# A change to a kernel

A Trainium2 kernel in raw Bass. Each change is traced through the code before it is run; then its result is given, and at the end why.

## The inputs

The reference program's inputs, by name, type and shape:

~~~text
L0_attn_x: float32 [4, 1024, 256]
L0_attn_W_DQ: float32 [256, 64]
L0_attn_W_UQ: float32 [64, 256]
L0_attn_W_QR: float32 [64, 128]
L0_attn_W_DKV: float32 [256, 64]
L0_attn_W_UK: float32 [64, 256]
L0_attn_W_UV: float32 [64, 256]
L0_attn_W_KR: float32 [256, 8]
L0_attn_W_O: float32 [256, 256]
L0_ffn_Wg: float32 [256, 8]
L0_ffn_W1: float32 [8, 256, 512]
L0_ffn_b1: float32 [8, 512]
L0_ffn_W2: float32 [8, 512, 256]
L0_ffn_b2: float32 [8, 256]
~~~

## The kernel

This version passes the check below. Parts that the changes do not touch are left out, as marked.

~~~python
from contextlib import ExitStack
import concourse.bass as bass
import numpy as np
from concourse import mybir
ALU = mybir.AluOpType
ACT = mybir.ActivationFunctionType
AX = mybir.AxisListType
F32 = mybir.dt.float32
F32R = mybir.dt.float32r
I32 = mybir.dt.int32
U32 = mybir.dt.uint32
P = 128
B, S, D = 4, 1024, 256
HEADS, DH, DR, LAT = 16, 16, 8, 64
QUAD = 32
GROUPS = HEADS // 4
TILES = S // P
CHUNK = 512
CHUNKS = S // CHUNK
DT = D // P
QUARTER = S // 4
FIRST_CONSTS = 3
# ... lines 23 to 29 stand in the diff
EPS = 1e-5
SCALE = float(DH + DR) ** -0.5
CLIP = 80.0
EXP_LO = float(np.exp(-CLIP * SCALE))
EXP_HI = float(np.exp(CLIP * SCALE))
# ... lines 35 to 42 stand in the diff
         for kt in range(4 * c + 4) for hp in range(2)]
NU = len(UNITS)
PER_G = NU // GROUPS
C0 = 8
LAG = 6
S_SLOTS, P_SLOTS = 2, LAG + 2
# ... lines 49 to 53 left out
MASKS_BEFORE = [sum(is_diag(v) for v in range(u)) for u in range(NU + 1)]
N_MASK = MASKS_BEFORE[NU]
PLAN = dict(proj=[1, 3, 5, 6], ot=[9, 15], at=[10, 13, 18, 20],
            wo=[11, 14, 19, 21], x1t=[10, 11, 14, 16],
            lg=[12, 13, 17, 18], x_t=[19, 20, 21, 23], rk=[10],
            c_t=[14, 18], kr=[19, 20, 23], v=[10, 11, 12, 13])
# ... lines 60 to 62 left out
def misc_jobs(proj):
    jobs = {}
    def place(kind, group, positions, first=0):
        for n, i in enumerate(positions):
            assert group * PER_G + i not in jobs
            jobs[group * PER_G + i] = (kind, n + first)
    for g in range(GROUPS):
# ... lines 70 to 72 left out
    for kind, g in (("at", 0), ("wo", 0), ("x1t", 1), ("lg", 1), ("x_t", 1), ("rk", 2), ("c_t", 2), ("kr", 2),
# ... lines 74 to 76 left out
def misc_turns(jobs):
    assert len(jobs) % 2 == 0
# ... lines 79 to 84 left out
JOBS = {"proj": 16, "ot": 8, "at": 4, "wo": 4, "x1t": 4, "lg": 4, "rk": 1, "x_t": 4, "c_t": 2,
# ... lines 86 to 101 left out
class Tally:
# ... lines 103 to 111 left out
    def leave(self, iterations):
        assert self.n - self.at == self.per, f"{self.n - self.at} steps in the loop"
        self.n, self.reg = self.at + iterations * self.per, None
def layer(nc, x, w_dq, w_uq, w_qr, w_dkv, w_uk, w_uv, w_kr, w_o, wg, w1, b1, w2, b2,
          c_ident, c_sel, c_rope, c_rope_q, c_tri, c_iota, out, dbg=None):
    ctx = ExitStack()
    with ctx:
        def sem(name):
            return ctx.enter_context(nc.semaphore(name))
        psum_scope = ExitStack()
        def psum(name, shape, where=None):
            return (where or psum_scope).enter_context(nc.psum_tensor(name, shape, F32))
        x1_d = dbg[0] if dbg else nc.dram_tensor("x1_scratch", (TOKENS, D), F32).ap()
        xs_d = dbg[1] if dbg else nc.dram_tensor("expert_in_scratch", (SPARE + P, ROW), F32).ap()
        ys_d = nc.dram_tensor("expert_out_scratch", (DUMMY + TOPK * TOKENS, D), F32).ap()
        keep = ctx
        def sb(name, shape, dt=F32, where=None):
            return (where or keep).enter_context(nc.sbuf_tensor(name, shape, dt))
        ident = sb("ident", [P, P])
        iota = sb("iota", [P, MOE_TILES + 1])
        lane = iota[:, MOE_TILES:MOE_TILES + 1]
        load = sb("load", [P, TILES + 1, E])
        gate_all = sb("gate_all", [P, B, TOPK, TILES])
        table = sb("table", [P, 2, MOE_TILES], I32)
        tile_expert = sb("tile_expert", [P, MOE_TILES])
        tail_row = sb("tail_row", [P, E], I32)
        with ExitStack() as operands:
# ... lines 139 to 147 stand in the diff
        s_later = sem("later_constants_loaded")
        s_xin = [sem(f"x_loaded{i}") for i in range(2)]
        s_stack = [sem(f"stack_loaded{i}") for i in range(2)]
        s_z = sem("z_loaded")
        s_x1st = sem("x1_stored")
        s_scat = sem("x1_scattered")
# ... lines 154 to 158 left out
        s_qk = sem("scores_ready")
# ... lines 160 to 164 left out
        ready = {k: sem(f"{k}_in_psum") for k in JOBS}
        taken = {k: sem(f"{k}_taken") for k in JOBS}
        s_hi, s_lo = sem("high_parts_ready"), sem("low_parts_ready")
# ... lines 168 to 175 left out
        s_zero_rows, s_spare = sem("zero_rows_ready"), sem("spare_rows_zeroed")
        s_w = sem("expert_weights_loaded")
        tails_ready, tables_ready = sem("tail_rows_ready"), sem("tile_tables_ready")
        tails_zero = sem("region_tails_zeroed")
        c_tab = sem("table_chain")
        c_main, c_late, c_pool = sem("dve_chain"), sem("dve_chain_late"), sem("pool_chain")
        attn_scope = ExitStack()
        A = attn_scope
        wdown = sb("wdown", [P, DT, P], where=A)
        wup = sb("wup", [P, 2, 2, GROUPS, 4, QUAD], F32R, where=A)
        wkr = sb("wkr", [P, DT, QUAD], where=A)
        wuv = sb("wuv", [P, 2, D], F32R, where=A)
        wo = sb("wo", [P, DT, D], where=A)
        wgate = sb("wgate", [P, DT, E], where=A)
        sel = sb("sel", [P, 4, P], where=A)
        tri = sb("tri", [P, 2, P], where=A)
        rope = sb("rope", [P, S], where=A)
        rope_q = sb("rope_q", [P, QUARTER], where=A)
        x_in = sb("x_in", [P, 2, 2, D], where=A)
        cq_t = sb("cq_t", [P, S], F32R, where=A)
        ckv_t = sb("ckv_t", [P, S], F32R, where=A)
        c_low = sb("c_low", [P, 2, CHUNK], F32R, where=A)
        kr_part = sb("kr_part", [P, QUARTER], where=A)
        kr = sb("kr", [P, S], where=A)
        full = sb("full", [P, 2, CHUNK], where=A)
        v_new = sb("v_new", [P, TILES, 4 * DH], where=A)
        v_aug = sb("v_aug", [P, TILES, HEADS, DH + 1], where=A)
        p_sb = sb("p_sb", [P, P_SLOTS, 2, CHUNK], where=A)
        up_whole = p_sb[:, 0].rearrange("p a (g j q) -> p a g j q", g=GROUPS, j=4)
        uv_whole = p_sb[:, 1, 0, 0:D]
        o_t = sb("o_t", [P, 2, CHUNK], where=A)
        recip = sb("recip", [P, 4, 4], where=A)
        attn = sb("attn", [P, TILES, D], where=A)
        attn_t = sb("attn_t", [P, 2, DT, 2 * P], where=A)
        z = sb("z", [P, TILES, ROW], where=A)
# ... lines 211 to 215 left out
        NT = MOE_TILES
        EXPERT, READ = range(2)
        cmp = piece(0, NT, E)
        over = piece(NT * E, E, TOKENS // P)
        tile_u, tile_r, t128 = (piece(NT * E + E * TOKENS // P + i * NT, NT) for i in range(3))
        n_tiles, ends, row_shift = (piece(NT * E + E * TOKENS // P + 3 * NT + i * E, E) for i in range(3))
# ... lines 222 to 253 left out
        with nc.Block() as block:
            @block.sync
            def _(sp):
# ... lines 257 to 268 left out
                def x_in_load(b, m):
                    sp.wait_ge(ready["x_t"], b * 4 + m - 1)
                    sp.nop(nofuse=True)
                    sp.dma_start(x_in[:, m % 2], x_tiles[b * 4 + m]).then_inc(s_xin[m % 2], 16)
                def stack(b, g):
                    sp.wait_ge(s_lo, (b * GROUPS + g + 1) * 4)
                    sp.nop(nofuse=True)
                    if not (isinstance(b, int) and b * GROUPS + g < 2):
                        sp.wait_ge(s_qk, (b * GROUPS + g - 1) * PER_G)
                    for j in range(4):
                        for r in range(4):
                            q_part, k_part = r // 2, 2 + r % 2
                            sp.dma_start(stacks[QUAD * r:QUAD * (r + 1), g % 2, j].bitcast(F32),
                                         home[QUAD * j:QUAD * (j + 1), q_part:k_part + 1:k_part - q_part, :].bitcast(F32)
                                         ).then_inc(s_stack[j // 2], 16)
# ... lines 284 to 290 left out
                def body(b, late, nxt):
# ... lines 292 to 307 left out
                    if late:
                        sp.wait_ge(s_x1, 8 * b)
                        sp.nop(nofuse=True)
# ... lines 311 to 335 left out
                assert n == FIRST_CONSTS + PROLOGUE_CONSTS + LATER_CONSTS
                stack_latents(0, 1)
                stack(0, 0)
                body(0, False, True)
                with sp.Fori(1, B - 1) as b:
                    body(b, True, True)
                body(B - 1, True, False)
                sp.wait_ge(s_x1st, 16 * (B - 1))
# ... lines 344 to 356 stand in the diff
                sp.wait_ge(s_x1, 8 * B)
                sp.dma_start(x1_batch[B - 1], z[:, :, 0:D]).then_inc(s_x1st, 16)
                sp.wait_ge(s_zero_rows, 1)
                sp.dma_start(xs_d[SPARE:SPARE + P, :], zero_rows).then_inc(s_spare, 16)
                sp.wait_ge(tails_ready, 1)
                for e in range(E):
                    row = sp.value_load(tail_row[0:1, e:e + 1], min_val=0, max_val=SPARE - P)
                    sp.dma_start(xs_d[bass.ds(row, P), :], zero_rows).then_inc(tails_zero, 16)
                sp.wait_ge(tails_zero, 16 * E)
                sp.wait_ge(s_spare, 16)
                sp.wait_ge(s_w, 16 * WEIGHT_LOADS)
# ... lines 368 to 370 left out
            def _(pe):
                last = {}
                def job(kind, n, b, sequence=None):
                    misc = bank_for(kind, n, sequence)
                    key = -1 - sequence if isinstance(sequence, int) else sequence.index((kind, n)) % (2 * S_SLOTS)
# ... lines 376 to 378 left out
                    if kind == "x_t":
                        pe.wait_ge(s_xin[n % 2], (b * 2 + n // 2 + 1) * 16)
                        for dt in range(DT):
                            for t in range(2):
                                mm = nc.tensor.transpose(misc[:, (dt * 2 + t) * P:(dt * 2 + t + 1) * P],
                                                         x_in[:, n % 2, t, dt * P:(dt + 1) * P], ident[:])
                    elif kind == "c_t":
                        pe.wait_ge(taken["x_t"], b * 4 + 2 * n + 2)
                        for dt in range(DT):
                            mm = nc.tensor.matmul(misc, wdown[:, dt, :], x_t[:, dt, n * CHUNK:(n + 1) * CHUNK],
                                                  start=dt == 0, stop=dt == DT - 1)
                    elif kind == "kr" and n == 0:
                        pe.wait_ge(taken["x_t"], b * 4 + 4)
                        for j in range(4):
                            for dt in range(DT):
                                mm = nc.tensor.matmul(misc[QUAD * j:QUAD * (j + 1), 0:QUARTER], wkr[:, dt, :],
                                                      x_t[:, dt, j * QUARTER:(j + 1) * QUARTER],
                                                      start=dt == 0, stop=dt == DT - 1)
                    elif kind == "kr":
                        pe.wait_ge(taken["kr"], b * 3 + 1)
                        for i in range(2):
                            mm = nc.tensor.matmul(misc[:, i * QUARTER:(i + 1) * QUARTER],
                                                  sel[:, 2 * (n - 1) + i, :], kr_part[:], start=True, stop=True)
                    elif kind == "v":
                        pe.wait_ge(s_cst[n // 2], (b + 1) * 32)
                        for t in range(2):
                            kt = 2 * n + t
                            for half in range(2):
                                mm = nc.tensor.matmul(misc[:, t * D:(t + 1) * D], ckv_t[:, kt * P:(kt + 1) * P],
                                                      wuv[:, half, :], start=half == 0, stop=half == 1)
                    elif kind == "proj":
                        g, c, is_k = n // 4, (n % 4) // 2, n % 2
                        pe.wait_ge(s_cst[c], (b + 1) * 32)
                        for half in range(2):
                            mm = nc.tensor.matmul(misc, wup[:, is_k, half, g].rearrange("p j d -> p (j d)"),
                                                  (ckv_t if is_k else cq_t)[:, c * CHUNK:(c + 1) * CHUNK],
                                                  start=half == 0, stop=half == 1)
                    elif kind == "ot":
                        pe.wait_ge(s_acc, b * 8 + n + 1)
                        for i in range(4):
                            mm = nc.tensor.transpose(misc[:, i * P:(i + 1) * P],
                                                     o_t[:, n % 2, i * P:(i + 1) * P], ident[:])
                    elif kind == "at":
                        pe.wait_ge(taken["ot"], b * 8 + (7 if n < 2 else 8))
                        for dt in range(DT):
                            for t in range(2):
                                mm = nc.tensor.transpose(misc[:, (dt * 2 + t) * P:(dt * 2 + t + 1) * P],
                                                         attn[:, 2 * n + t, dt * P:(dt + 1) * P], ident[:])
                    elif kind == "wo":
                        pe.wait_ge(taken["at"], b * 4 + n + 1)
                        for t in range(2):
                            for dt in range(DT):
                                mm = nc.tensor.matmul(misc[:, t * D:(t + 1) * D],
                                                      attn_t[:, n % 2, dt, t * P:(t + 1) * P], wo[:, dt, :],
                                                      start=dt == 0, stop=dt == DT - 1)
                    elif kind == "x1t":
                        pe.wait_ge(s_x1, b * 8 + 2 * n + 2)
                        for dt in range(DT):
                            for t in range(2):
                                mm = nc.tensor.transpose(misc[:, (dt * 2 + t) * P:(dt * 2 + t + 1) * P],
                                                         z[:, 2 * n + t, dt * P:(dt + 1) * P], ident[:])
                    elif kind == "lg":
                        pe.wait_ge(taken["x1t"], b * 4 + n + 1)
                        for t in range(2):
                            for dt in range(DT):
                                mm = nc.tensor.matmul(misc[:, t * E:(t + 1) * E],
                                                      attn_t[:, n % 2, dt, t * P:(t + 1) * P], wgate[:, dt, :],
                                                      start=dt == 0, stop=dt == DT - 1)
                    elif kind == "rk":
# ... lines 448 to 450 left out
                        for a in range(2):
                            mm = nc.tensor.matmul(misc[:, a * tn * E:(a + 1) * tn * E], tri[:, a, :],
                                                  hots[:, span(h), :].rearrange("p t e -> p (t e)"),
                                                  start=True, stop=True)
                    mm.then_inc(ready[kind], 1)
                def qk(b, u):
                    g, c, kt, hp = UNITS[u]
                    o = offset_in_chunk(c, kt)
                    if u % PER_G < 2:
                        pe.wait_ge(s_stack[hp], (b * GROUPS + g + 1) * STACK_DMAS * 16)
                    if not (isinstance(b, int) and b == 0 and u < S_SLOTS):
                        pe.wait_ge(s_exp, b * NU + u - S_SLOTS + 1)
                    for a in range(2):
                        j = 2 * hp + a
                        mm = nc.tensor.matmul(scores[:, u % S_SLOTS, a, o:CHUNK],
# ... lines 466 to 468 left out
                    mm.then_inc(s_qk, 1)
                def pv(b, u):
# ... lines 471 to 480 left out
                    else:
                        pe.wait_ge(s_clip, b * NU + u + 2)
                    for j in range(4):
                        mm = nc.tensor.matmul(acc[QUAD * j:QUAD * j + DH + 1, (2 * g + c) % 2, o:CHUNK],
# ... lines 485 to 487 left out
                    mm.then_inc(s_pv, 1)
# ... lines 489 to 537 left out
                pe.wait_ge(s_exp, B * NU)
# ... lines 539 to 544 left out
            def _(act):
                def exp(b, u):
                    _, c, kt, _ = UNITS[u]
                    o = offset_in_chunk(c, kt)
                    act.wait_ge(s_qk, b * NU + u + 1)
                    if not (isinstance(b, int) and b == 0 and u < P_SLOTS):
                        act.wait_ge(s_pv, b * (NU // 2) + (u - P_SLOTS) // 2 + 1)
                    nc.scalar.activation(p_sb[:, u % P_SLOTS, :, o:CHUNK], scores[:, u % S_SLOTS, :, o:CHUNK],
                                         ACT.Exp, scale=SCALE).then_inc(s_exp, 1)
                def evac(kind, n, b, sequence=None):
                    act.wait_ge(ready[kind], b * JOBS[kind] + n + 1)
                    misc = bank_for(kind, n, sequence)
                    m2 = misc.rearrange("p (a n) -> p a n", a=2)
                    if kind == "x_t":
                        if not (isinstance(b, int) and b == 0):
                            act.wait_ge(ready["kr"], b * 3)
                        to = x_t[:, :, n * 2 * P:(n + 1) * 2 * P]
                    elif kind == "c_t":
                        if not (isinstance(b, int) and b == 0):
                            act.wait_ge(ready["proj"], b * 16)
                            act.wait_ge(ready["v"], b * 4)
                        for to, rows in ((cq_t, slice(0, LAT)), (ckv_t, slice(LAT, P))):
                            nc.scalar.copy(to[rows, n * CHUNK:(n + 1) * CHUNK], misc[rows]).then_inc(s_chi, 1)
                        return
                    elif kind == "v":
                        if not (isinstance(b, int) and b == 0):
                            act.wait_ge(s_vcopy, b)
                            act.wait_ge(s_pv, (b - 1) * (NU // 2) + (GROUPS - 1) * PER_G // 2)
# ... lines 573 to 576 left out
                    elif kind == "at":
                        if n >= 2:
                            act.wait_ge(ready["wo"], b * 4 + n - 1)
                        else:
                            act.wait_ge(ready["ot"], b * 8 + 7)
                        to = attn_t[:, n % 2, :, :]
                    elif kind == "x1t":
                        if n >= 2:
                            act.wait_ge(ready["lg"], b * 4 + n - 1)
                        to = attn_t[:, n % 2, :, :]
                    nc.scalar.copy(to, m2).then_inc(taken[kind], 1)
                def acc_out(b, n):
                    units = PER_G * (n // 2) + (C0 if n % 2 == 0 else PER_G)
                    act.wait_ge(s_pv, (b * NU + units) // 2 if isinstance(b, int) else b * (NU // 2) + units // 2)
                    if not (isinstance(b, int) and b == 0 and n < 2):
                        act.wait_ge(ready["ot"], b * 8 + n - 1)
# ... lines 593 to 632 left out
            def _(dve):
                main, late_t = Tally(), Tally()
                def evac(kind, n, b, sequence=None):
                    dve.wait_ge(ready[kind], b * JOBS[kind] + n + 1)
# ... lines 637 to 649 left out
                    elif kind == "kr":
                        nc.vector.tensor_copy(kr[:, (n - 1) * CHUNK:n * CHUNK], misc).then_inc(taken[kind], 1)
                    elif kind == "proj":
# ... lines 653 to 656 left out
                        if is_k:
                            dve.wait_ge(taken["kr"], b * 3 + c + 2)
                            nc.vector.tensor_tensor(full[:, 1, :], misc, kr[:, cs], ALU.add).then_inc(taken[kind], 1)
                        else:
                            nc.vector.tensor_tensor(full[:, 0, :], misc, rope[:, cs], ALU.mult).then_inc(taken[kind], 1)
                        if n % 4 == 0 and not (isinstance(b, int) and b * 4 + g == 0):
                            for i in range(2):
                                dve.wait_ge(s_stack[i], (b * GROUPS + g) * STACK_DMAS * 16)
                        dve.wait_ge(taken[kind], b * 16 + n + 1)
                        nc.vector.tensor_copy(home[:, 2 * is_k, cs], full[:, is_k, :]).then_inc(s_hi, 1)
                    elif kind == "ot":
                        g, c = n // 2, n % 2
                        m4 = misc.rearrange("p (i j r) -> p i j r", i=4, j=4)
                        if not (isinstance(b, int) and b == 0):
                            dve.wait_ge(ready["at"], (b - 1) * 4 + 2 * c + 2)
# ... lines 672 to 677 left out
                    elif kind == "wo":
                        dve.wait_ge(s_z, (b + 1) * 16)
                        zz = z[:, 2 * n:2 * n + 2, 0:D]
                        nc.vector.tensor_tensor(zz, m2, zz, ALU.add).then_inc(taken[kind], 1)
# ... lines 682 to 701 left out
                def largest(b, h=None):
                    ts, tiles = span(h), tiles_of(h)
                    dve.wait_ge(taken["lg"], part(b, h, 4))
                    if not (isinstance(b, int) and b == 0):
                        dve.wait_ge(s_eexp, b)
                        dve.wait_ge(ready["rk"], b)
# ... lines 708 to 717 left out
                def experts_of(b, h=None, before=0):
# ... lines 719 to 730 left out
                    nc.vector.tensor_tensor(hots[:, ts], hot[:, 0, ts], hot[:, 1, ts], ALU.add).then_inc(s_hot, 1)
# ... lines 732 to 766 left out
                def clip(b, u):
                    _, c, kt, _ = UNITS[u]
                    o = offset_in_chunk(c, kt)
                    dve.wait_ge(s_exp, b * NU + u + 1)
                    pp = p_sb[:, u % P_SLOTS, :, o:CHUNK]
                    nc.vector.tensor_scalar(pp, pp, EXP_LO, EXP_HI, ALU.max, ALU.min).then_inc(s_clip, 1)
                def v_place(b):
                    if not (isinstance(b, int) and b == 0):
                        dve.wait_ge(s_pv, b * (NU // 2))
# ... lines 776 to 819 left out
                def tables():
# ... lines 821 to 827 left out
                    nc.vector.tensor_tensor(tail_row[:], counts, row_shift, ALU.add).then_inc(tails_ready, 1)
# ... lines 829 to 854 left out
                    nc.vector.tensor_tensor(table[:, READ, :], tile_r, t128, ALU.subtract).then_inc(tables_ready, 1)
# ... lines 856 to 865 left out
                up = up_whole.rearrange("p a g j q -> p a (g j q)")
                nc.vector.tensor_copy(wup[:, :, 0].rearrange("p a g j q -> p a (g j q)"), up).then_inc(c_main, 1)
# ... lines 868 to 881 left out
                nc.vector.tensor_scalar(token[:].rearrange("p t o -> p (t o)"), iota[:, 0:TILES], float(P),
                                        float(DUMMY + TOKENS - S), ALU.mult, ALU.add).then_inc(c_main, 1)
                dve.wait_ge(c_main, main.next())
                nc.vector.tensor_scalar(token[:].rearrange("p t o -> p (t o)"),
                                        token[:].rearrange("p t o -> p (t o)"), lane, None, ALU.add).then_inc(c_main, 1)
# ... lines 887 to 919 left out
            def _(pool):
                chain = Tally()
                def low_part(b, n):
# ... lines 923 to 925 left out
                    nc.gpsimd.tensor_tensor(home[:, 2 * is_k + 1, cs], full[:, is_k, :],
                                            home[:, 2 * is_k, cs].bitcast(F32), ALU.subtract).then_inc(s_lo, 1)
                def mask(b, u):
                    _, c, kt, _ = UNITS[u]
                    o = offset_in_chunk(c, kt)
                    pool.wait_ge(s_clip, b * NU + u + 1)
# ... lines 932 to 935 left out
                def rstd_of(b, h=None):
# ... lines 937 to 939 left out
                    nc.gpsimd.tensor_scalar(rstd[:, ts], mv[:, ts, 1:2], EPS, None, ALU.add).then_inc(c_pool, 1)
# ... lines 941 to 951 left out
                def body(b, late, nxt):
                    jobs = EDGE_JOBS if isinstance(b, int) else LOOP_JOBS
                    turns = misc_turns(jobs)
                    for u in range(NU):
                        if u in jobs and jobs[u][0] == "proj":
                            n = jobs[u][1]
                            if u < 3 * PER_G:
                                low_part(b, (u // PER_G + 1) * 4 + n)
# ... lines 960 to 975 left out
                with pool.Fori(1, B - 1) as b:
# ... lines 977 to 981 left out
                    rstd_of(B - 1, h)
                for h in range(2):
                    for n in range(h * TILES, (h + 1) * TILES):
                        scatter(B - 1, n, h)
# ... lines 986 to 994 stand in the diff
        c_dest = sem("destination_chain")
        s_res = sem("residuals_loaded")
        rows = sb("rows", [P, 2, TOPK, TILES, D])
# ... lines 998 to 1019 stand in the diff
                def load_rows(n, slot, first=False):
                    row = sp.value_load(table[0:1, READ, bass.ds(n, 1)], min_val=0, max_val=SPARE)
                    if not first:
                        sp.wait_ge(s_xsT_ps, n - 1)
# ... lines 1024 to 1039 stand in the diff
                    pe.wait_ge(s_xs[slot], 16 * (n // 2 + 1) if isinstance(n, int) else (n - slot) * 8 + 16)
                    if not first:
                        pe.wait_ge(s_xsT, n - 1)
                    for dt in range(DT):
# ... lines 1044 to 1066 stand in the diff
                    if not first:
                        pe.wait_ge(s_y, n - 1)
                    for f in range(FT):
# ... lines 1070 to 1093 stand in the diff
                    act.wait_ge(s_xsT_ps, n + 1)
                    if not first:
# ... lines 1096 to 1134 stand in the diff
                    if not first:
                        dve.wait_ge(s_yst[slot], (n - slot) * 8)
                    dve.wait_ge(c_dest, 2 * n + 2)
# ... lines 1138 to 1158 stand in the diff
                    pool.wait_ge(s_y, n + 1)
                    pool.wait_ge(s_dest, n + 1)
                    pool.nop(nofuse=True)
                    nc.gpsimd.indirect_dma_start(
                        out=ys_d, out_offset=bass.IndirectOffsetOnAxis(ap=dest[:, slot], axis=0),
                        in_=y[:, slot, :], in_offset=None).then_inc(s_yst[slot], 16)
# ... lines 1165 to 1172 stand in the diff
        s_sum = sem("sums_ready")
        s_st = sem("final_stats_ready")
        s_rs = sem("final_rstd_ready")
        s_o = sem("out_ready")
        s_ost = sem("out_stored")
        c_fin, c_fp = sem("final_chain"), sem("final_pool_chain")
        F = ExitStack()
        gate_cur = sb("gate_cur", [P, 2, TOPK, TILES], where=F)
# ... lines 1181 to 1187 left out
        ys_batch = ys_d[DUMMY:DUMMY + TOPK * TOKENS, :].rearrange("(k b t p) d -> k b p t d", k=TOPK, b=B, p=P)
        FREE = 2 * TILES
        def batch_rows(b):
            return res[:].rearrange("p b t d -> p (b t) d")[:, bass.ds(b * TILES, TILES), :]
        def half(hf):
            return slice(hf * HALF, (hf + 1) * HALF)
        with nc.Block() as block:
            @block.sync
            def _(sp):
                def load(b):
                    i = b % 2
                    for hf in range(2):
                        if b >= 2:
                            sp.wait_ge(s_sum, (b - 2) * TILES + (hf + 1) * HALF)
                        for k in range(TOPK):
# ... lines 1203 to 1208 left out
            def _(act):
                with act.Fori(0, B // 2) as pair:
                    for i in range(2):
                        b = 2 * pair + i
                        for hf in range(2):
                            act.wait_ge(s_rs, b * 2 + hf + 1)
                            for t in range(hf * HALF, (hf + 1) * HALF):
                                nc.scalar.activation(batch_rows(b)[:, t, :], batch_rows(b)[:, t, :], ACT.Identity,
                                                     bias=shift[:, i, t, :], scale=frs[:, i, t, :]).then_inc(s_o, 1)
                            act.wait_ge(s_o, FREE + b * TILES + (hf + 1) * HALF)
                            act.nop(nofuse=True)
                            act.dma_start(out_pairs[i, pair, :, half(hf), :], batch_rows(b)[:, half(hf), :]
                                          ).then_inc(s_ost, 16)
            @block.gpsimd
            def _(pool):
# ... lines 1224 to 1226 left out
                with pool.Fori(0, B // 2) as pair:
                    chain.enter(pair, 0, 12)
                    for i in range(2):
                        for hf in range(2):
                            ts = half(hf)
                            pool.wait_ge(s_st, (2 * pair + i) * TILES + (hf + 1) * HALF)
                            pool.nop(nofuse=True)
                            nc.gpsimd.tensor_scalar(frs[:, i, ts], fmv[:, i, ts, 1:2], EPS, None, ALU.add
# ... lines 1235 to 1239 left out
                            pool.nop(nofuse=True)
# ... lines 1241 to 1243 left out
                            pool.nop(nofuse=True)
                            nc.gpsimd.tensor_tensor(shift[:, i, ts], shift[:, i, ts], frs[:, i, ts], ALU.mult
                                                    ).then_inc(s_rs, 1)
                chain.leave(B // 2)
# ... lines 1248 to 1254 stand in the diff
                    for k, signal in enumerate((c_fin, s_sum)):
                        for t in tiles:
                            nc.vector.scalar_tensor_tensor(
                                batch_rows(b)[:, t, :], rows[:, i, k, t, :], gate_cur[:, i, k, t:t + 1],
                                batch_rows(b)[:, t, :],
                                ALU.mult, ALU.add).then_inc(signal, 1)
# ... lines 1261 to 1265 left out
                    dve.nop(nofuse=True)
# ... lines 1267 to 1270 left out
                    dve.nop(nofuse=True)
                    for t in tiles:
                        nc.vector.bn_aggr(fmv[:, i, t, :], fst[:, i, t, :]).then_inc(s_st, 1)
                with dve.Fori(0, B // 2) as pair:
                    steps.enter(pair, 0, 4 * TILES)
                    for i in range(2):
                        b = 2 * pair + i
# ... lines 1278 to 1285 left out
def constants():
    ident = np.eye(P, dtype=np.float32)
# ... lines 1288 to 1324 left out
~~~

## The check

Each version is built for the chip and then run in the instruction-level simulator with its race detector on. The run must end, and the outputs must be finite and agree with the reference within bounds. A version can fail by a data race, a semaphore race, a deadlock, NaN or inf, wrong values, a read of memory that it has not written, or a refusal by the build. The simulator fills memory that was never written with NaN and refuses most reads of bytes that still belong to an earlier tile. The race detector takes semaphore waits and drains, with what follows from them, as order. Queue order serves between TensorE's matmuls and transposes, except in the row-tile case below; on another engine it does not order a compute instruction's write after an earlier compute instruction's read, whatever the distance. It also counts as data races, when nothing orders them, two engines on one PSUM bank and 32-partition quadrant, reads included; two matmuls from different row tiles of one tiling mode into one bank and quadrant; and two Pool instructions in which different Q7 cores both read or both write the same 16 partitions, the cores being counted from each operand's start partition. A wait on an engine's compute instruction covers its earlier compute instructions. Most reads of SBUF or PSUM bytes last written under another tensor's name are refused, padding included.

## Change 1, to the kernel above

~~~diff
--- before.py
+++ after.py
@@ -23,7 +23,7 @@
 PROLOGUE_CONSTS = 12
 LATER_CONSTS = 4
 DVE_MAIN_STEPS, DVE_LATE_STEPS = 8, 48
-WEIGHT_LOADS = 2 * 8 + 2
+WEIGHT_LOADS = 8 + 2
 STACK_DMAS = 8
 E, TOPK, HID = 8, 2, 512
 FT = HID // P
@@ -35,8 +35,9 @@
 TOKENS = B * S
 REGION = TOKENS + P
 SPARE = E * REGION
-MOE_TILES = (TOKENS * TOPK + E * (P - 1)) // P + 1
-assert MOE_TILES % 2 == 0
+MOE_TILES = (TOKENS * TOPK + E * (P - 1)) // P
+W1_SLOTS = 4
+LOOP_START, LOOP_END = 4, (MOE_TILES - 2) // W1_SLOTS * W1_SLOTS
 ROW = D + 2
 DUMMY = 2 * P
 UNITS = [(g, c, kt, hp) for g in range(GROUPS) for c in range(CHUNKS)
@@ -139,9 +140,8 @@
             stacks = sb("stacks", [P, 2, 4, 2, S], F32R, where=operands)
             home = sb("home", [P, 4, S], F32R, where=operands)
             x_t = sb("x_t", [P, DT, S], where=operands)
-        w1_sb = sb("w1_sb", [P, E, DT, HID])
         w2_sb = sb("w2_sb", [P, E, FT, D])
-        b1_sb = sb("b1_sb", [P, E, HID])
+        b1_rows = sb("b1_rows", [E * FT, P])
         b2_sb = sb("b2_sb", [P, E, D])
         s_first = sem("first_constants_loaded")
         s_const = sem("prologue_constants_loaded")
@@ -344,13 +344,11 @@
                 sp.wait_ge(s_scat, 256 * (B - 1))
                 sp.dma_start(z[:, :, 0:D], x_batch[B - 1]).then_inc(s_z, 16)
                 sp.wait_ge(s_qk, (B - 1) * NU + 3 * PER_G)
-                for e in range(E):
-                    sp.dma_start(w1_sb[:, e], w1[e].rearrange("(t p) n -> p t n", p=P)).then_inc(s_w, 16)
                 sp.wait_ge(ready["kr"], 3 * B)
                 sp.dma_start(b2_sb[:], b2.partition_broadcast(P)).then_inc(s_w, 16)
                 for i in range(2):
                     sp.wait_ge(s_stack[i], B * GROUPS * STACK_DMAS * 16)
-                sp.dma_start(b1_sb[:], b1.partition_broadcast(P)).then_inc(s_w, 16)
+                sp.dma_start(b1_rows[:], b1.rearrange("e (f p) -> (e f) p", p=P)).then_inc(s_w, 16)
                 sp.wait_ge(s_qk, B * NU)
                 for e in range(E):
                     sp.dma_start(w2_sb[:, e], w2[e].rearrange("(t p) n -> p t n", p=P)).then_inc(s_w, 16)
@@ -986,9 +984,10 @@
         psum_scope.close()
         attn_scope.close()
         s_xs = [sem(f"rows_loaded{i}") for i in range(2)]
+        s_w1 = [sem(f"up_weights_loaded{i}") for i in range(W1_SLOTS)]
+        s_bias_ps, s_bias = sem("bias_t_in_psum"), sem("bias_t_ready")
         s_xsT_ps, s_xsT = sem("rows_t_in_psum"), sem("rows_t_ready")
-        s_h_ps, s_h = sem("hidden_in_psum"), sem("hidden_ready")
-        s_hT_ps, s_hT = sem("hidden_t_in_psum"), sem("hidden_t_ready")
+        s_h_ps, s_hT = sem("hidden_t_in_psum"), sem("hidden_t_ready")
         s_y_ps, s_y = sem("expert_out_in_psum"), sem("expert_out_ready")
         s_yst = [sem(f"expert_out_stored{i}") for i in range(2)]
         s_dest = sem("destinations_ready")
@@ -998,22 +997,22 @@
         res = sb("res", [P, B, TILES, D])
         moe_scope = ExitStack()
         M = moe_scope
+        w1_sb = sb("w1_sb", [P, W1_SLOTS, DT, HID], where=M)
+        b1_t = sb("b1_t", [P, E * FT], where=M)
         xs = sb("xs", [P, 2, ROW], where=M)
         mine = sb("mine", [P, 2, 1], where=M)
         destf = sb("destf", [P, MOE_TILES], where=M)
         dest = sb("dest", [P, 2, 1], U32, where=M)
         dummy = sb("padding_rows", [P, 2, 1], where=M)
         xs_t = sb("xs_t", [P, 2, DT, P], where=M)
-        h = sb("h", [P, 2, HID], where=M)
         h_t = sb("h_t", [P, 2, FT, P], where=M)
         y = sb("y", [P, 2, D], where=M)
         ps_x = [psum(f"ps_x{i}", [P, CHUNK], M) for i in range(2)]
         ps_h = [psum(f"ps_h{i}", [P, CHUNK], M) for i in range(2)]
-        ps_t = [psum(f"ps_t{i}", [P, CHUNK], M) for i in range(2)]
         ps_y = [psum(f"ps_y{i}", [P, CHUNK], M) for i in range(2)]
-        LOOP_END = MOE_TILES - 2
-        assert B * TILES < MOE_TILES // 2
+        ps_b = psum("ps_b", [P, CHUNK], M)
         x1_tiles = x1_d.rearrange("(n p) d -> n p d", p=P)
+        w1_experts = w1.rearrange("e (t p) n -> e p t n", p=P)
         with nc.Block() as block:
             @block.sync
             def _(sp):
@@ -1024,16 +1023,31 @@
                         sp.wait_ge(c_dest, 2 * n - 2)
                     sp.nop(nofuse=True)
                     sp.dma_start(xs[:, slot, :], xs_d[bass.ds(row, P), :]).then_inc(s_xs[slot], 16)
+                def load_up(n, slot, first=False):
+                    e = sp.value_load(table[0:1, EXPERT, bass.ds(n, 1)], min_val=0, max_val=E - 1)
+                    if not first:
+                        sp.wait_ge(s_h_ps, n - W1_SLOTS + 1)
+                    sp.nop(nofuse=True)
+                    sp.dma_start(w1_sb[:, slot], w1_experts[bass.ds(e, 1)].rearrange("o p t n -> p (o t) n")
+                                 ).then_inc(s_w1[slot], 16)
                 load_rows(0, 0, True)
+                load_up(0, 0, True)
                 load_rows(1, 1, True)
-                with sp.Fori(1, B * TILES + 1) as pair:
-                    load_rows(2 * pair, 0)
-                    load_rows(2 * pair + 1, 1)
-                    sp.dma_start(res[:].rearrange("p b t d -> p (b t) d")[:, bass.ds(pair - 1, 1), :],
-                                 x1_tiles[bass.ds(pair - 1, 1)].rearrange("n p d -> p n d")).then_inc(s_res, 16)
-                with sp.Fori(B * TILES + 1, MOE_TILES // 2) as pair:
-                    load_rows(2 * pair, 0)
-                    load_rows(2 * pair + 1, 1)
+                for n in range(1, W1_SLOTS):
+                    load_up(n, n, True)
+                for n in range(2, LOOP_START):
+                    load_rows(n, n % 2)
+                    load_up(n + 2, (n + 2) % W1_SLOTS)
+                with sp.Fori(LOOP_START // W1_SLOTS, LOOP_END // W1_SLOTS) as four:
+                    for k in range(W1_SLOTS):
+                        load_rows(W1_SLOTS * four + k, k % 2)
+                        load_up(W1_SLOTS * four + k + 2, (k + 2) % W1_SLOTS)
+                    sp.dma_start(res[:].rearrange("p b t d -> p (b t) d")[:, bass.ds(2 * four - 2, 2), :],
+                                 x1_tiles[bass.ds(2 * four - 2, 2)].rearrange("n p d -> p n d")).then_inc(s_res, 16)
+                for n in range(LOOP_END, MOE_TILES):
+                    load_rows(n, n % 2)
+                    if n + 2 < MOE_TILES:
+                        load_up(n + 2, (n + 2) % W1_SLOTS)
             @block.tensor
             def _(pe):
                 def rows_t(n, slot, first=False):
@@ -1044,23 +1058,17 @@
                         mm = nc.tensor.transpose(ps_x[slot][:, dt * P:(dt + 1) * P],
                                                  xs[:, slot, dt * P:(dt + 1) * P], ident[:])
                     mm.then_inc(s_xsT_ps, 1)
-                def up(n, slot, first=False):
-                    e = pe.value_load(table[0:1, EXPERT, bass.ds(n, 1)], min_val=0, max_val=E - 1)
+                def up(n, slot, held, loads, first=False):
                     pe.wait_ge(s_xsT, n + 1)
-                    if not first:
-                        pe.wait_ge(s_h, n - 1)
-                    for dt in range(DT):
-                        mm = nc.tensor.matmul(ps_h[slot][:, :], xs_t[:, slot, dt, :], w1_sb[:, e, dt, :],
-                                              start=dt == 0, stop=dt == DT - 1)
-                    mm.then_inc(s_h_ps, 1)
-                def hidden_t(n, slot, first=False):
-                    pe.wait_ge(s_h, n + 1)
+                    pe.wait_ge(s_w1[held], 16 * loads)
                     if not first:
                         pe.wait_ge(s_hT, n - 1)
                     for f in range(FT):
-                        mm = nc.tensor.transpose(ps_t[slot][:, f * P:(f + 1) * P],
-                                                 h[:, slot, f * P:(f + 1) * P], ident[:])
-                    mm.then_inc(s_hT_ps, 1)
+                        for dt in range(DT):
+                            mm = nc.tensor.matmul(ps_h[slot][:, f * P:(f + 1) * P],
+                                                  w1_sb[:, held, dt, f * P:(f + 1) * P], xs_t[:, slot, dt, :],
+                                                  start=dt == 0, stop=dt == DT - 1)
+                    mm.then_inc(s_h_ps, 1)
                 def down(n, slot, first=False):
                     e = pe.value_load(table[0:1, EXPERT, bass.ds(n, 1)], min_val=0, max_val=E - 1)
                     pe.wait_ge(s_hT, n + 1)
@@ -1070,24 +1078,23 @@
                         mm = nc.tensor.matmul(ps_y[slot][:, 0:D], h_t[:, slot, f, :], w2_sb[:, e, f, :],
                                               start=f == 0, stop=f == FT - 1)
                     mm.then_inc(s_y_ps, 1)
+                nc.tensor.transpose(ps_b[:, 0:E * FT], b1_rows[:], ident[0:E * FT, 0:E * FT]).then_inc(s_bias_ps, 1)
                 rows_t(0, 0, True)
-                def turn(n, slot):
+                def turn(n, k, loads):
                     static = isinstance(n, int)
+                    if not static or n + 1 < MOE_TILES:
+                        rows_t(n + 1, (k + 1) % 2, static and n < 1)
                     if not static or n < MOE_TILES:
-                        up(n, slot, static and n < 2)
-                    if not static or 1 <= n <= MOE_TILES:
-                        hidden_t(n - 1, 1 - slot, static and n < 3)
-                    if not static or n + 1 < MOE_TILES:
-                        rows_t(n + 1, 1 - slot, static and n < 1)
-                    if not static or n >= 2:
-                        down(n - 2, slot, static and n < 4)
-                for n in range(4):
-                    turn(n, n % 2)
-                with pe.Fori(2, LOOP_END // 2) as pair:
-                    for k in range(2):
-                        turn(2 * pair + k, k)
-                for n in range(LOOP_END, MOE_TILES + 2):
-                    turn(n, n % 2)
+                        up(n, k % 2, k % W1_SLOTS, loads, static and n < 2)
+                    if not static or n >= 1:
+                        down(n - 1, (k + 1) % 2, static and n < 3)
+                for n in range(LOOP_START):
+                    turn(n, n, 1)
+                with pe.Fori(LOOP_START // W1_SLOTS, LOOP_END // W1_SLOTS) as four:
+                    for k in range(W1_SLOTS):
+                        turn(W1_SLOTS * four + k, k, four + 1)
+                for n in range(LOOP_END, MOE_TILES + 1):
+                    turn(n, n, n // W1_SLOTS + 1)
             @block.scalar
             def _(act):
                 def rows_out(n, slot, first=False):
@@ -1096,39 +1103,37 @@
                         act.wait_ge(s_h_ps, n - 1)
                     nc.scalar.copy(xs_t[:, slot].rearrange("p t n -> p (t n)"), ps_x[slot][:, 0:D]).then_inc(s_xsT, 1)
                 def relu_out(n, slot, first=False):
-                    act.wait_ge(s_hT_ps, n + 1)
+                    e = act.value_load(table[0:1, EXPERT, bass.ds(n, 1)], min_val=0, max_val=E - 1)
+                    act.wait_ge(s_h_ps, n + 1)
                     if not first:
                         act.wait_ge(s_y_ps, n - 1)
-                    nc.scalar.activation(h_t[:, slot].rearrange("p t n -> p (t n)"), ps_t[slot][:, :],
-                                         ACT.Relu).then_inc(s_hT, 1)
+                    for f in range(FT):
+                        out = nc.scalar.activation(h_t[:, slot, f, :], ps_h[slot][:, f * P:(f + 1) * P], ACT.Relu,
+                                                   bias=b1_t[:, bass.ds(e * FT + f, 1)])
+                    out.then_inc(s_hT, 1)
                 rows_out(0, 0, True)
-                rows_out(1, 1, True)
-                relu_out(0, 0, True)
-                rows_out(2, 0)
-                relu_out(1, 1, True)
-                rows_out(3, 1)
-                with act.Fori(1, LOOP_END // 2) as pair:
-                    for k in range(2):
-                        n = 2 * pair
-                        relu_out(n + k, k)
-                        rows_out(n + k + 2, k)
-                for n in range(MOE_TILES - 2, MOE_TILES):
-                    relu_out(n, n % 2)
+                act.wait_ge(s_bias, 1)
+                def turn(n, k):
+                    static = isinstance(n, int)
+                    if not static or n + 1 < MOE_TILES:
+                        rows_out(n + 1, (k + 1) % 2, static and n < 1)
+                    relu_out(n, k % 2, static and n < 2)
+                for n in range(LOOP_START):
+                    turn(n, n)
+                with act.Fori(LOOP_START // W1_SLOTS, LOOP_END // W1_SLOTS) as four:
+                    for k in range(W1_SLOTS):
+                        turn(W1_SLOTS * four + k, k)
+                for n in range(LOOP_END, MOE_TILES):
+                    turn(n, n)
             @block.vector
             def _(dve):
-                def hidden(n, slot, first=False):
-                    e = dve.value_load(table[0:1, EXPERT, bass.ds(n, 1)], min_val=0, max_val=E - 1)
-                    dve.wait_ge(s_h_ps, n + 1)
-                    if not first:
-                        dve.wait_ge(s_hT_ps, n - 1)
-                    static = isinstance(n, int)
-                    dve.wait_ge(s_xs[slot], 16 * (n // 2 + 1) if static else (n - slot) * 8 + 16)
+                def destinations(n, slot):
+                    dve.wait_ge(s_xs[slot], 16 * (n // 2 + 1) if isinstance(n, int) else (n - slot) * 8 + 16)
                     nc.vector.tensor_tensor(mine[:, slot], xs[:, slot, D + 1:D + 2],
                                             tile_expert[:, bass.ds(n, 1)], ALU.is_equal).then_inc(c_dest, 1)
                     dve.wait_ge(c_dest, 2 * n + 1)
                     nc.vector.scalar_tensor_tensor(destf[:, bass.ds(n, 1)], mine[:, slot], float(-TOKENS),
                                                    xs[:, slot, D:D + 1], ALU.mult, ALU.add).then_inc(c_dest, 1)
-                    nc.vector.tensor_tensor(h[:, slot, :], ps_h[slot][:, :], b1_sb[:, e, :], ALU.add).then_inc(s_h, 1)
                 def expert_out(n, slot, first=False):
                     e = dve.value_load(table[0:1, EXPERT, bass.ds(n, 1)], min_val=0, max_val=E - 1)
                     dve.wait_ge(s_y_ps, n + 1)
@@ -1138,21 +1143,23 @@
                     nc.vector.tensor_tensor(dest[:, slot], destf[:, bass.ds(n, 1)], dummy[:, slot],
                                             ALU.max).then_inc(s_dest, 1)
                     nc.vector.tensor_tensor(y[:, slot, :], ps_y[slot][:, 0:D], b2_sb[:, e, :], ALU.add).then_inc(s_y, 1)
+                dve.wait_ge(s_bias_ps, 1)
+                nc.vector.tensor_copy(b1_t[:], ps_b[:, 0:E * FT]).then_inc(s_bias, 1)
                 for slot in range(2):
                     nc.vector.tensor_scalar(dummy[:, slot], lane, float(slot * P), None, ALU.add)
-                hidden(0, 0, True)
-                hidden(1, 1, True)
-                hidden(2, 0)
-                expert_out(0, 0, True)
-                hidden(3, 1)
-                expert_out(1, 1, True)
-                with dve.Fori(2, MOE_TILES // 2) as pair:
-                    for k in range(2):
-                        n = 2 * pair
-                        hidden(n + k, k)
-                        expert_out(n + k - 2, k)
-                for n in range(MOE_TILES - 2, MOE_TILES):
-                    expert_out(n, n % 2)
+                def turn(n, k):
+                    static = isinstance(n, int)
+                    if not static or n < MOE_TILES:
+                        destinations(n, k % 2)
+                    if not static or n >= 1:
+                        expert_out(n - 1, (k + 1) % 2, static and n < 3)
+                for n in range(LOOP_START):
+                    turn(n, n)
+                with dve.Fori(LOOP_START // W1_SLOTS, LOOP_END // W1_SLOTS) as four:
+                    for k in range(W1_SLOTS):
+                        turn(W1_SLOTS * four + k, k)
+                for n in range(LOOP_END, MOE_TILES + 1):
+                    turn(n, n)
             @block.gpsimd
             def _(pool):
                 def store_rows(n, slot):
@@ -1165,8 +1172,10 @@
                 with pool.Fori(0, MOE_TILES // 2) as pair:
                     store_rows(2 * pair, 0)
                     store_rows(2 * pair + 1, 1)
+                for n in range(MOE_TILES // 2 * 2, MOE_TILES):
+                    store_rows(n, n % 2)
                 for slot in range(2):
-                    pool.wait_ge(s_yst[slot], 8 * MOE_TILES)
+                    pool.wait_ge(s_yst[slot], 16 * ((MOE_TILES + 1 - slot) // 2))
         moe_scope.close()
         s_rows = [[sem(f"rows_loaded{i}{hf}") for hf in range(2)] for i in range(2)]
         s_gate = sem("batch_gates_ready")
@@ -1248,7 +1257,7 @@
             @block.vector
             def _(dve):
                 steps = Tally()
-                dve.wait_ge(s_res, 16 * B * TILES)
+                dve.wait_ge(s_res, 8 * B * TILES)
                 def sum_half(b, i, hf):
                     tiles = range(hf * HALF, (hf + 1) * HALF)
                     dve.wait_ge(s_rows[i][hf], (b - i) * 16 + 32)
~~~

### Trace

1. Hunks, in order.
 - WEIGHT_LOADS goes 18 → 10.
 - MOE_TILES loses its +1, and W1_SLOTS, LOOP_START and LOOP_END appear.
 - `w1_sb` leaves the persistent tensors, and `b1_sb` [P,8,512] becomes `b1_rows` [32,128].
 - The eight w1 loads go, and the b1 load changes shape.
 - Semaphores `s_w1[4]`, `s_bias_ps` and `s_bias` are new. `s_h` and `s_hT_ps` go.
 - `w1_sb` [P,4,2,512] and `b1_t` [P,32] are allocated in M. `h` and `ps_t` go, and `ps_b` is new.
 - Sync gets `load_up` and loops of four; `res` loads take two tiles.
 - PE `up` writes the transposed hidden and `hidden_t` goes. The turns are re-ordered.
 - ACT `relu_out` adds the bias; DVE has `destinations` in place of `hidden`.
 - Pool stores a tail tile. The `s_res` wait becomes 8*B*TILES.

2. Constants. (8192 + 1016) // 128 = 71, the largest possible sum of per-expert rounded tiles. LOOP_END = 69 // 4 * 4 = 68, so `four` runs 1..16 and n runs 4..67, with 68, 69 and 70 peeled. Loads counted in `s_w`: b2, b1 and 8 of w2 = 10, equal to WEIGHT_LOADS.

3. Residuals: four = 1 loads tiles 0,1 and four = 16 loads tiles 30,31. That is 16 DMAs × 16 = 256 = 8*4*8, which matches the final wait.

4. w1 ring. `load_up(n)` waits `s_h_ps >= n - 3`, which is `up(n-4)` complete, the last reader of that slot. In the loop k=0, four=1 loads tile 6 into slot 2; four=16, k=3 loads tile 69 into slot 1; the peel at 68 loads tile 70 into slot 2. PE waits 16*(four+1): tile 4 needs 32 on slot 0, its second load. Tile 68 waits 16*18, and slot 0 has had tiles 0,4,..,68 = 18 loads. The ring closes.

5. PE against ACT. `up(n)` waits `s_xsT >= n+1` and `s_hT >= n-1`, so `relu_out(n-2)` has left `ps_h[slot]`. `relu_out(n)` waits `s_y_ps >= n-1`, so `down(n-2)` has left `h_t[slot]`. `rows_out(n+1)` waits `s_h_ps >= n`, so `up(n-1)` has left `xs_t`. Could the order rows_out(n+1) before relu_out(n) cycle? `up(n)` needs of ACT only rows_out(n) and relu_out(n-2), both from earlier ACT turns, and rows_t(n+1) needs load_rows(n+1), behind load_up(n+2) waiting for up(n-2). No cycle.

6. Accumulation: the four f groups in one `ps_h` bank run one after another. Each start clears bits for finished groups only, so their data stays (the Trainium skill, PSUM page: only bits are cleared, not data). Banks: 2+2+2+1 = 7.

7. Bias: the transpose of `b1_rows` [32,128] gives `ps_b[:, 0:32]`, column e*4+f, partition p, as `bias=b1_t[:, bass.ds(e * FT + f, 1)]` expects. Only the last of four activations increments `s_hT`, and it covers the earlier three. Pool end waits: 16*36 for slot 0 and 16*35 for slot 1, which match 71 tiles.

8. Persistent space. `with ExitStack() as operands:` closes after `stacks`, `home` and `x_t`, and the following tensors reuse those bytes. Per partition, from base Z: stacks 2*4*2*1024*4 = 64 KiB at 0..64, home 16 KiB at 64..80, x_t 8 KiB at 80..88. Before: w1_sb 32 KiB at 0..32 (stack slot 0), w2_sb 32 KiB at 32..64 (slot 1), b1_sb 16 KiB at 64..80 (home), b2_sb 8 KiB at 80..88 (x_t). The fit is exact, and each load's wait is for the matching owner: s_qk through group 2, s_qk B*NU, s_stack, and ready["kr"].

9. After: w2_sb 0..32, b1_rows 32..32.5 (512 bytes per partition, reserved on all), b2_sb 32.5..40.5. Now b2 lies on stack slot 1, while its waits are `s_qk (B-1)*NU + 3*PER_G` and `ready["kr"], 3 * B`. Group 3 of the last batch uses slot g % 2 = 1, and its `qk` reads of `stacks` may still run. No wait covers all of them for b2_sb. The `b2_sb` DMA write races with PE reads.

10. Is anything else moved? The attention scope follows these tensors. It formerly began at 88 and now begins at 40.5 KiB, inside live operands. Adding: wdown 1 → 41.5; wup 8 → 49.5; wkr .25, wuv 2, wo 2 → 53.75; wgate .0625, sel 2, tri 1 → 56.81; rope 4 → 60.81; rope_q 1 → 61.81; x_in 4 → 65.81; cq_t 4 → 69.81; ckv_t 4 → 73.81; c_low 4 → 77.81; kr_part 1 → 78.81; kr 4 → 82.81; full 4 → 86.81. So wdown, wup, wuv, wo, sel and rope lie on stack slot 1; x_in, cq_t, ckv_t, c_low and kr_part on home; kr and full on x_t. Could the allocator have kept 88 KiB reserved? Then the old version would hold operands 88 + weights 88 + about 117 for the attention scope, beyond 208 KiB. So the bytes really are reused.

11. First conflict in time. DVE after proj 0 writes `home[:, 0, 0:512]` at 64..66, over the end of x_in slot 1 and the start of cq_t. Pool, in `low_part(0, 0)`, writes `home[:, 1, 0:512]` at 68..70. PE's proj 1 reads ckv_t columns 0..511 at 69.81..71.81 and proj 2 reads cq_t columns 512.. at 67.81..69.81. Those matmuls wait on `s_cst` and the bank hand-off; nothing printed makes Pool's write wait for proj 1 or 2, since low part 0 follows only the high part of proj 0. The low_part wait line is left out, but proj 4 later reads cq_t anyway, whose bytes then belong to `home`.

12. Weighing. The expert stage traces clean. The fault is in the reuse of operand bytes: the attention tensors overlap stacks, home and x_t from the first batch, and b2/b1 loads overlap slot 1 in the last. Unordered writes against PE reads should be met first, at the low and high part writes of batch 0. A refusal of bytes last written under another name is the close second, wrong values or NaN after that. The forecast is a data race.

Verdict before the run: it fails with a data race (chance of passing: 4 in 100).

### Result

The version failed with a data race.

~~~text
RaceCondition: Single-core race (core 0)
WRITE(home) without proper synchronization with prior op READ(ckv_t) which is PE instruction #34, but this WRITE is only synchronized with PE instructions through #30.
Prior Instruction I-650 :  PE Matmult out=[dt.float32@scores_set+512:[[2048, 128], [1, 512]]] in=[dt.float32r@ckv_t_set:[[1024, 128], [1, 512]], dt.float32r@wup_set+1536:[[2048, 128], [1, 128]]] start_tensor_calc=False stop_tensor_calc=True tile_size=(128, 128) tile_position=(0, 0)  update:S[proj_in_psum]++1
Current Instruction I-6956 :  PL TensorTensor wait:S[high_parts_ready]>=1 out=[dt.float32r@home_set+1024:[[4096, 128], [1, 512]]] in=[dt.float32@full_set:[[1024, 128], [1, 512]], dt.float32@home_set:[[4096, 128], [1, 512]]] op=AluOpType.subtract  update:S[low_parts_ready]++1
~~~

## Trying a fix

Step 11, on step 10's layout: Pool's I-6956 is low part 0 writing `home_set+1024`, ordered through PE #30; PE #34, I-650, is proj 1 reading `ckv_t`. Reserving 12160 words before `b1_rows` restores 88 KiB and cures step 9's `b2_sb` load too, its existing waits fitting again.

~~~diff
--- before.py
+++ after.py
@@ -142,4 +142,5 @@
             x_t = sb("x_t", [P, DT, S], where=operands)
         w2_sb = sb("w2_sb", [P, E, FT, D])
+        operand_gap = sb("operand_gap", [P, (2 * 4 * 2 + 4 + DT) * S - E * FT * D - P - E * D])
         b1_rows = sb("b1_rows", [E * FT, P])
         b2_sb = sb("b2_sb", [P, E, D])
~~~

The gap puts `b1_rows` at 79.5 KiB in `home`, guarded by `s_stack`, and `b2_sb` at 80 in `x_t`, guarded by `ready["kr"]`. Attention starts at 88 again, where it fitted. The expert stage adds `rows` and `res`, 64 KiB, and about 26.5 for M, near 180 in all. Its ring and hand-offs ran after the failure point and were not tested; they trace clean, so a pass is likely. Chance of passing: 86 in 100.

The patched version passed the check.

The pass confirms that `operand_gap` keeps the attention tensors off the live operands, and that the expert stage runs; the patched version was not run on a chip. This cures the fault and adds no order. It gives up the 47.5 KiB per partition by which the change had shrunk these tensors, and that space stays reserved into the expert stage. No run showed the race of the `b1_rows` and `b2_sb` loads alone, so that part of the cure rests on the code.

## Why change 1 failed

Tensors may share bytes only if each is done with the values that it holds there before the other is written, and something that counts as order, such as waits or drains with what follows from them, makes it so; where both still have values to be read, no wait helps. The rule is applied here from the code's scopes: `operands` closes while its tensors are still in use. Before the change, the weights laid over those 88 KiB filled them exactly, so the attention scope began beyond them.

A chip would be harmed: even in this order proj 4 and proj 5 later read `cq_t` and `ckv_t` bytes overwritten by `home` (not run).

The trace in hindsight. Steps 10 and 11 decided it and hold: the first added up the scopes, the second named the pair. Step 10's list stops short: `wkr`, `wgate`, `tri`, `rope_q` and `x_in` (61.81 to 65.81) also lie on stack slot 1, `kr` (78.81 to 82.81) also on `home`, and `v_new` (86.81 to 88.81) also touches `x_t`. Step 11 rested on a left-out Pool wait; the message shows it as `high_parts_ready` >= 1. The reuse of closed bytes, argued in step 10 from the 208 KiB limit, is confirmed by the overlap. Step 9's second fault, the b2 load over stack slot 1 during group 3, was not reached; the patched version puts both loads back over the owners that their waits cover. The clean trace of the expert stage fits the later pass, which keeps that code.

To carry over. When tensors laid over a closed but still live scope shrink or move, add up their bytes against that scope and see what is allocated next, then recheck each load's wait against the tensor now beneath it.
